# A change to a kernel

A Trainium2 kernel in Tile for eight cores. Each change is traced through the code before it is run; then its result is given, and at the end why.

## The inputs

From the reference program:

~~~python
kernel_name = 'mk_macaron_d2_jaxref_r8_3435a4'
~~~

The reference program's inputs, by name, type and shape, before any split over the cores:

~~~text
L0_attn_x: bfloat16 [16, 256, 128]
L0_attn_wq: bfloat16 [128, 1024]
L0_attn_wk_down: bfloat16 [128, 64]
L0_attn_wv_down: bfloat16 [128, 64]
L0_attn_wk_up: bfloat16 [32, 128]
L0_attn_wv_up: bfloat16 [32, 128]
L0_attn_wo: bfloat16 [1024, 128]
L0_ffn_router_w: bfloat16 [8, 128]
L0_ffn_expert_fc: bfloat16 [8, 128, 512]
L0_ffn_expert_proj: bfloat16 [8, 128, 512]
L1_attn_Wq: bfloat16 [128, 128]
L1_attn_Wk: bfloat16 [128, 32]
L1_attn_Wv: bfloat16 [128, 32]
L1_attn_Wo: bfloat16 [128, 128]
L1_ffn_router_w: bfloat16 [32, 128]
L1_ffn_router_bias: bfloat16 [32]
L1_ffn_gate_w: bfloat16 [32, 128, 128]
L1_ffn_up_w: bfloat16 [32, 128, 128]
L1_ffn_down_w: bfloat16 [32, 128, 128]
L1_ffn_sgate_w: bfloat16 [512, 128]
L1_ffn_sup_w: bfloat16 [512, 128]
L1_ffn_sdown_w: bfloat16 [128, 512]
~~~

## The kernel

This version passes the check below.

~~~python
import math
import ml_dtypes
import numpy as np
import concourse.bass as bass
import concourse.tile as tile
from concourse import mybir
from concourse.kernels.custom_comms.mesh import tile_mesh_allgather_device
BF = mybir.dt.bfloat16
NPBF = ml_dtypes.bfloat16
F32 = mybir.dt.float32
ALU = mybir.AluOpType
ACTF = mybir.ActivationFunctionType
AX = mybir.AxisListType
T = 256
NSEQ = 2
def input_shard_spec():
    return {"L0_attn_x": (("core_a", "core_b", "hbm"), None, None)}
def _tables():
    D, H, G = 128, 16, 4
    hd = D // H
    inv = 1.0 / 10000.0 ** (np.arange(0, D, 2, dtype=np.float32) / D)
    ang = np.arange(T, dtype=np.float32)[:, None] * inv[None, :]
    angk = ang[:, : hd // 2]
    d = np.arange(D)
    cq = np.cos(ang)[:, d // 2].T
    sq = np.sin(ang)[:, d // 2].T
    ck = np.cos(angk)[:, (d % hd) // 2].T
    sk = np.sin(angk)[:, (d % hd) // 2].T
    rope = np.stack([cq, sq, ck, sk], axis=1).astype(np.float32)
    p = np.arange(128)
    ident = np.eye(128, dtype=np.float32)
    NEG = -1.0e30
    row_mask = np.where(p[None, :] <= p[:, None], 0.0, NEG)
    col_mask = row_mask.T
    sel = np.zeros((128, 4, 128), np.float32)
    for j in range(4):
        sel[(p % 32) == j, j, :] = -1.0
    base = np.concatenate([ident, row_mask, col_mask, -ident], axis=1).astype(NPBF)
    sel = sel.reshape(128, -1).astype(NPBF)
    cols = np.zeros((128, 12), np.float32)
    for j in range(4):
        cols[:, j] = ((p // 8) % 4 == j).astype(np.float32)
        cols[:, 8 + j] = (p // 32 == j).astype(np.float32)
    return rope.reshape(128, -1), base, sel, cols
NPB = 8
BIAS = 10000.0
GS = ((0, 1, 2, 3),)
GSS = ((0, 1), (2, 3))
PRI = {
    "_ub": -300, "attn0.0.1.a": -3021, "attn0.0.1.b": -16897, "attn0.1.1.a": -12029,
    "attn0.1.1.b": 22923, "attn1.0.1.a": -19368, "attn1.0.1.b": -51723, "attn1.1.1.a": -5167,
    "attn1.1.1.b": 25690, "ffn0.0.1.a": 11780, "ffn0.0.1.b": -3353, "ffn0.0.2.a": 10280,
    "ffn0.0.2.b": -18390, "ffn0.1.1.a": -8486, "ffn0.1.1.b": -2016, "ffn0.1.2.a": -14696,
    "ffn0.1.2.b": -23477, "ffn1.0.1.a": -3689, "ffn1.0.1.b": -21677, "ffn1.0.2.a": 32892,
    "ffn1.0.2.b": 18056, "ffn1.1.1.a": -22771, "ffn1.1.1.b": -29905, "ffn1.1.2.a": 36918,
    "ffn1.1.2.b": 441,
}
SEM = 185.0
TICK = 3413.3
LAT = {
    ("PE", "DVE"): 196.0, ("PE", "ACT"): 197.0, ("ACT", "DVE"): 152.0, ("DVE", "ACT"): 130.0,
    ("DVE", "POOL"): 155.0, ("POOL", "DVE"): 80.0, ("ACT", "POOL"): 180.0, ("DVE", "PE"): 176.0,
    ("ACT", "PE"): 180.0, ("POOL", "PE"): 180.0, ("DVE", "DVE"): 110.0, ("ACT", "ACT"): 110.0,
    ("POOL", "POOL"): 101.0, ("PE", "PE"): 0.0,
}
ENGS = ("PE", "DVE", "ACT", "POOL", "SP")
class _Ref:
    def __init__(self, lt, box, chain):
        self.lt, self.box, self.chain = lt, box, chain
    def _add(self, name, a, k):
        return _Ref(self.lt, self.box, self.chain + [(name, a, k)])
    def __getitem__(self, i):
        return self._add("__getitem__", (i,), {})
    def rearrange(self, *a, **k):
        return self._add("rearrange", a, k)
    def unsqueeze(self, *a):
        return self._add("unsqueeze", a, {})
    def to_broadcast(self, *a):
        return self._add("to_broadcast", a, {})
    def resolve(self):
        o = self.lt.real()
        for name, a, k in self.chain:
            o = getattr(o, name)(*a, **k)
        return o
class _LT:
    def __init__(self, pool, shape, dt, name, tag=None):
        self.pool, self.shape, self.dt, self.name, self.tag = pool, shape, dt, name, tag or name
        self.acc = []
        self.tile = None
        self.users = 0
    def real(self):
        if self.tile is None:
            kw = {"tag": self.tag} if self.tag != self.name else {}
            self.tile = self.pool.pool.tile(self.shape, self.dt, name=self.name, **kw)
        return self.tile
    def __getitem__(self, idx):
        t = idx if isinstance(idx, tuple) else (idx,)
        box = []
        for d, n in enumerate(self.shape):
            i = t[d] if d < len(t) else slice(None)
            if isinstance(i, int):
                box.append((i, i + 1))
            else:
                a = 0 if i.start is None or i.step not in (None, 1) else i.start
                b = n if i.stop is None else i.stop
                box.append((a, b))
        if self.pool.psum:
            box = [(0, n) for n in self.shape]
        return _Ref(self, tuple(box), [("__getitem__", (idx,), {})])
class _Pool:
    def __init__(self, pool, bufs, psum=False):
        self.pool, self.bufs, self.psum = pool, bufs, psum
    def tile(self, shape, dt, name, tag=None):
        return _LT(self, shape, dt, name, tag)
def _hit(a, b):
    return all(x0 < y1 and y0 < x1 for (x0, x1), (y0, y1) in zip(a, b))
class _Op:
    __slots__ = ("alts", "deps", "succ", "lts", "fn", "table", "mode", "rel", "prio", "n", "fin", "eng", "left", "tail", "bias", "label", "pair", "via", "src", "tmp")
class _Rec:
    def __init__(self, nc):
        self.nc, self.ops, self.cur, self.bias, self.label, self.count = nc, [], None, 0.0, None, {}
    def stage(self, name, s):
        k = (name, s)
        self.count[k] = self.count.get(k, 0) + 1
        self.label = f"{name}.{s}.{self.count[k]}.a"
    def part(self):
        self.label = self.label[:-1] + "b"
    def op(self, alts, writes, reads, fn, table=None, mode=128, rel=0.0, tail=0.0):
        if self.cur is not None:
            self.cur[0].extend(writes)
            self.cur[1].extend(reads)
            self.cur[2].append(fn)
            return
        o = _Op()
        o.alts, o.table, o.mode, o.rel, o.tail = alts, table, mode, rel, tail
        o.fn = fn
        o.n = len(self.ops)
        o.pair = o.via = o.src = o.tmp = None
        o.bias = self.bias
        o.label = self.label
        deps, o.lts = set(), set()
        for r in reads:
            if isinstance(r, _Ref):
                for (p, box, w) in r.lt.acc:
                    if w and _hit(box, r.box):
                        deps.add(p)
        for r in writes:
            for (p, box, w) in r.lt.acc:
                if _hit(box, r.box):
                    deps.add(p)
        for r, w in [(r, False) for r in reads if isinstance(r, _Ref)] + [(r, True) for r in writes]:
            if r.lt not in o.lts:
                o.lts.add(r.lt)
                r.lt.users += 1
            r.lt.acc.append((o, r.box, w))
        deps.discard(o)
        o.deps = deps
        o.succ = []
        for d in deps:
            d.succ.append(o)
        self.ops.append(o)
        return o
    def pair(self, key, tmp, src, ucost, ufn, out, reads, direct, dfn, via, vfn):
        u = self.op([("ACT", ucost)], [tmp], [src], lambda e: ufn(e) if e == "ACT" else None)
        h = self.op(via, [out], [tmp, src] + reads, lambda e: vfn(e) if u.eng == "ACT" else dfn(e))
        u.pair, u.via, u.src, u.tmp = h, (key, direct, via), src.lt, tmp.lt
    def group(self, cost, mode=128, rel=0.0):
        return _Group(self, cost, mode, rel)
class _Group:
    def __init__(self, rec, cost, mode, rel):
        self.rec, self.cost, self.mode, self.rel = rec, cost, mode, rel
    def __enter__(self):
        self.rec.cur = ([], [], [])
    def __exit__(self, *a):
        w, r, fns = self.rec.cur
        self.rec.cur = None
        def fn(eng):
            return [f(eng) for f in fns][-1]
        self.rec.op([("PE", self.cost)], w, r, fn, mode=self.mode, rel=self.rel)
def _schedule(ops, table_pen=600.0, window=60.0, pri=PRI):
    for o in reversed(ops):
        c = min(x for _, x in o.alts) + o.tail
        o.prio = c + max((q.prio + SEM for q in o.succ), default=0.0)
        o.left = len(o.deps)
    free = {e: 0.0 for e in ENGS}
    slots = {}
    usesleft = {}
    alts = {}
    lts = {}
    tick = {}
    base = {}
    table, mode = [None], [128]
    ready = [o for o in ops if o.left == 0]
    order = []
    def pe_time(t, c, o):
        w = 0.5 if o.mode == 32 else 1.0
        work, x = c, t
        marks = []
        while work > 1e-6:
            i = int(x // TICK)
            sp = 1.625
            if tick.get(i - 1, 0.0) >= 3060:
                sp = 1.0 if tick.get(i - 2, 0.0) >= 3060 else 0.8125
            room = (i + 1) * TICK - x
            d = min(room, work * sp)
            marks.append((i, d / sp * 256.0 / 131.0 * w))
            work -= d / sp
            x += max(d, 1e-3)
        return x - t, marks
    while ready:
        cands = []
        for o in ready:
            s_t = 0.0
            ok = True
            need = {}
            olts = lts.get(o, o.lts)
            nop = False
            if o.pair is not None:
                key, direct, via = o.via
                if free["DVE"] - max(free["ACT"], max([d.fin for d in o.deps])) < pri.get(key, 600.0):
                    nop = True
                    olts = olts - {o.tmp}
            for lt in olts:
                if lt in usesleft:
                    continue
                key = (id(lt.pool), lt.tag)
                need[key] = need.get(key, 0) + 1
                sl = slots.setdefault(key, [0.0] * lt.pool.bufs)
                if len(sl) < need[key]:
                    ok = False
                    break
                s_t = max(s_t, sorted(sl)[need[key] - 1])
            if not ok:
                continue
            bo = None
            for eng, cost in [("NOP", 0.0)] if nop else alts.get(o, o.alts):
                t = base.get((o, eng))
                if t is None:
                    t = o.rel
                    for d in o.deps:
                        lat = LAT.get((d.eng, eng), SEM if eng != "NOP" and d.eng != "NOP" else 0.0)
                        t = max(t, d.fin + lat)
                    base[o, eng] = t
                t = max(t, s_t, free.get(eng, 0.0))
                sel = t
                c = cost
                if eng == "ACT" and o.table and table[0] != o.table:
                    c += 1283.0
                    sel += table_pen
                if eng == "PE":
                    if o.mode // 100 != mode[0] // 100:
                        sel += 60.0
                f = sel + c
                if bo is None or f < bo[0]:
                    bo = (f, sel, t, eng, c)
            cands.append((bo[1], bo, o))
        if not cands:
            raise RuntimeError("no candidate")
        tmin = min(c[0] for c in cands)
        pick = None
        for sel, bo, o in cands:
            if sel <= tmin + window:
                k = o.prio + o.bias + pri.get(o.label, 0.0)
                if pick is None or k > pick[0]:
                    pick = (k, bo, o)
        _, (f, sel, t, eng, c), o = pick
        if eng == "PE":
            c, marks = pe_time(t, c, o)
            for i, n in marks:
                tick[i] = tick.get(i, 0.0) + n
            if o.mode // 100 != mode[0] // 100:
                c += 109.0
            mode[0] = o.mode
        o.eng, o.fin = eng, t + c + o.tail
        if eng != "NOP":
            free[eng] = t + c
        if eng == "ACT" and o.table:
            table[0] = o.table
        olts = lts.get(o, o.lts)
        if eng == "NOP":
            olts = olts - {o.tmp}
            lts[o.pair] = o.pair.lts - {o.tmp}
            alts[o.pair] = o.via[1]
        for lt in olts:
            if lt not in usesleft:
                sl = slots[(id(lt.pool), lt.tag)]
                sl.sort()
                sl.pop(0)
                usesleft[lt] = lt.users
                lt.last = 0.0
        if o.pair is not None and eng == "ACT":
            lts[o.pair] = o.pair.lts - {o.src}
            usesleft[o.src] -= 1
        for lt in olts:
            usesleft[lt] -= 1
            lt.last = max(lt.last, o.fin)
            if usesleft[lt] == 0:
                slots[(id(lt.pool), lt.tag)].append(lt.last + SEM)
        ready.remove(o)
        order.append((t, o))
        for q in o.succ:
            q.left -= 1
            if q.left == 0:
                ready.append(q)
    assert len(order) == len(ops)
    return order
def kernel(tc: tile.TileContext, ins: dict, outs: list) -> None:
    from contextlib import ExitStack
    with ExitStack() as ctx:
        _body(ctx, tc, ins, outs)
def _body(ctx, tc, ins, outs):
    nc = tc.nc
    ctx.enter_context(nc.allow_low_precision(reason="bf16 activations"))
    W = ctx.enter_context(tc.sbuf_pool(name="w", bufs=1))
    S = ctx.enter_context(tc.sbuf_pool(name="s", bufs=1))
    R = ctx.enter_context(tc.sbuf_pool(name="r", bufs=4))
    R2 = ctx.enter_context(tc.sbuf_pool(name="r2", bufs=2))
    PB = ctx.enter_context(tc.psum_pool(name="pb", bufs=NPB))
    DR = ctx.enter_context(tc.tile_pool(name="dr", bufs=1, space=bass.MemoryType.DRAM))
    rope_np, base_np, sel_np, cols_np = _tables()
    d_rope = nc.inline_tensor(rope_np, name="rope_tab")
    d_base = nc.inline_tensor(base_np, name="base_tab")
    d_sel = nc.inline_tensor(sel_np, name="sel_tab")
    d_cols = nc.inline_tensor(cols_np, name="cols_tab")
    def wt(shape, name, dt=BF):
        return W.tile(shape, dt, name=name)
    xb = wt([128, NSEQ, 2, 128], "xb")
    nc.sync.dma_start(out=xb[:, 0], in_=ins["L0_attn_x"][0].rearrange("(b p) d -> p b d", p=128))
    base = wt([128, 512], "base")
    nc.scalar.dma_start(out=base[:], in_=d_base[:, :])
    ident = base[:, 0:128]
    rmask = base[:, 128:256]
    cmask = base[:, 256:384]
    nident = base[:, 384:512]
    rw0 = wt([8, 128], "rw0")
    nc.sync.dma_start(out=rw0[:], in_=ins["L0_ffn_router_w"][:, :])
    fc = wt([128, 8, 512], "fc")
    for q in range(2):
        nc.sync.dma_start(out=fc[:, 2 * q : 2 * q + 2, :], in_=ins["L0_ffn_expert_fc"][2 * q : 2 * q + 2].rearrange("e d h -> d e h"))
    nc.scalar.dma_start(out=xb[:, 1], in_=ins["L0_attn_x"][1].rearrange("(b p) d -> p b d", p=128))
    prT = wt([128, 4, 1024], "prT")
    nc.sync.dma_start_transpose(out=prT[:], in_=ins["L0_ffn_expert_proj"].rearrange("e d h -> (e d) h"))
    nc.sync.dma_start(out=fc[:, 4:8, :], in_=ins["L0_ffn_expert_fc"][4:8].rearrange("e d h -> d e h"))
    wqT = wt([128, 8, 128], "wqT")
    nc.sync.dma_start_transpose(out=wqT[:], in_=ins["L0_attn_wq"][:, :])
    wkuT = wt([128, 1, 32], "wkuT")
    nc.sync.dma_start_transpose(out=wkuT[:], in_=ins["L0_attn_wk_up"][:, :])
    wvuT = wt([128, 1, 32], "wvuT")
    nc.sync.dma_start_transpose(out=wvuT[:], in_=ins["L0_attn_wv_up"][:, :])
    gT = wt([128, 32, 128], "gT")
    uT = wt([128, 32, 128], "uT")
    dT = wt([128, 32, 128], "dT")
    sgT = wt([128, 4, 128], "sgT")
    suT = wt([128, 4, 128], "suT")
    sdT = wt([128, 4, 128], "sdT")
    nc.sync.dma_start_transpose(
        out=sgT[:].rearrange("p a b -> p (a b)").unsqueeze(1), in_=ins["L1_ffn_sgate_w"][:, :]
    )
    nc.sync.dma_start_transpose(
        out=suT[:].rearrange("p a b -> p (a b)").unsqueeze(1), in_=ins["L1_ffn_sup_w"][:, :]
    )
    nc.sync.dma_start_transpose(out=sdT[:], in_=ins["L1_ffn_sdown_w"][:, :])
    for h in range(2):
        for t_, k_ in ((gT, "L1_ffn_gate_w"), (uT, "L1_ffn_up_w"), (dT, "L1_ffn_down_w")):
            nc.sync.dma_start_transpose(
                out=t_[:, 16 * h : 16 * h + 16, :].rearrange("p a b -> p (a b)").unsqueeze(1),
                in_=ins[k_][16 * h : 16 * h + 16].rearrange("e a b -> (e a) b"),
            )
    ones1 = wt([1, 128], "ones1")
    nc.vector.memset(ones1[:], 1.0)
    mhalf = wt([128, 2], "mhalf", F32)
    nc.vector.memset(mhalf[:], -0.5)
    VEC, POOLE, ACTE = nc.vector, nc.gpsimd, nc.scalar
    ENG = {"DVE": nc.vector, "POOL": nc.gpsimd, "ACT": nc.scalar}
    rec = _Rec(nc)
    W, S, R, R2 = _Pool(W, 1), _Pool(S, 1), _Pool(R, 4), _Pool(R2, 2)
    PB = _Pool(PB, NPB, True)
    def rz(x):
        return x.resolve() if isinstance(x, _Ref) else x
    def mm(out, lhsT, rhs, **kw):
        reads = [lhsT, rhs] + ([] if kw["start"] else [])
        rec.op([("PE", 0)], [out], reads, lambda e: nc.tensor.matmul(rz(out), lhsT=rz(lhsT), rhs=rz(rhs), **kw))
    def tp(out, in_, idt):
        rec.op([("PE", 0)], [out], [in_], lambda e: nc.tensor.transpose(rz(out), rz(in_), idt))
    def E(alts, name, out, *ins_, table=None, extra=(), rel=0.0, tail=0.0, **kw):
        if isinstance(alts, (int, float)):
            alts = [("DVE", alts)]
        kref = [v for v in kw.values() if isinstance(v, _Ref)]
        writes = [out] + list(extra)
        reads = [x for x in list(ins_) + kref if isinstance(x, _Ref) and x not in writes]
        def fn(e):
            k2 = {k: rz(v) for k, v in kw.items()}
            return getattr(ENG[e], name)(rz(out), *[rz(x) for x in ins_], **k2)
        rec.op(alts, writes, reads, fn, table=table, rel=rel, tail=tail)
    def copy(cost, out, in_, act=None):
        alts = ([("DVE", cost)] if cost else []) + ([("ACT", act)] if act else [])
        def fn(e):
            if e == "ACT":
                return nc.scalar.copy(rz(out), rz(in_))
            return nc.vector.tensor_copy(rz(out), rz(in_))
        rec.op(alts, [out], [in_], fn)
    def G(cost, mode=128, rel=0.0):
        return rec.group(cost, mode, rel)
    def pm():
        return PB.tile([128, 512], F32, name="pm", tag="pb")
    def pmb():
        return PB.tile([128, 1024], BF, name="pmb", tag="pb")
    def pb():
        return PB.tile([128, 2, T], F32, name="pb")
    def ld(name, shape, src, rel, dt=BF, dst=None):
        lt = W.tile(shape, dt, name=name)
        full = lt[tuple(slice(None) for _ in shape)]
        o = dst(full) if dst else full
        rec.op([("POOL", 531)], [full], [], lambda e: nc.gpsimd.dma_start(out=rz(o), in_=src), rel=rel, tail=2500.0)
        return full
    rec.bias = -1e6
    sel_f = ld("sel", [128, 512], d_sel[:, :], 9000.0)
    sel = sel_f[:, 0:512].rearrange("p (j k) -> p j k", j=4)
    cols = ld("cols", [128, 12], d_cols[:, :], 9000.0, dt=F32)
    wkd = ld("wkd", [128, 64], ins["L0_attn_wk_down"][:, :], 9000.0)
    wvd = ld("wvd", [128, 64], ins["L0_attn_wv_down"][:, :], 9000.0)
    wo0 = ld("wo0", [128, 8, 128], ins["L0_attn_wo"].rearrange("(h p) d -> p h d", p=128), 9000.0)
    rw1 = ld("rw1", [32, 128], ins["L1_ffn_router_w"][:, :], 30000.0)
    rb1 = ld("rb1", [1, 32], ins["L1_ffn_router_bias"][:].unsqueeze(0), 30000.0)
    wq1 = ld("wq1", [128, 128], ins["L1_attn_Wq"][:, :], 40000.0)
    wk1 = ld("wk1", [128, 32], ins["L1_attn_Wk"][:, :], 40000.0)
    wv1 = ld("wv1", [128, 32], ins["L1_attn_Wv"][:, :], 40000.0)
    wo1 = ld("wo1", [128, 128], ins["L1_attn_Wo"][:, :], 40000.0)
    rope = ld("rope", [128, 4, T], d_rope[:, :], 40000.0, dst=lambda r: r.rearrange("p a b -> p (a b)"))
    rec.bias = 0.0
    M256, M128 = 131.0, 66.0
    rw0T = W.tile([128, 8], BF, name="rw0T")
    t = pmb()
    with G(66, rel=3500.0):
        tp(t[:, 0:8], rw0[:], ident[0:8, 0:8])
    copy(75, rw0T[:, :], t[:, 0:8])
    xr = [[S.tile([128, 128], F32, name=f"xr{s}_{b}") for b in range(2)] for s in range(2)]
    wqe = W.tile([128, 2, 128], BF, name="wqe")
    woe = W.tile([128, 2, 128], BF, name="woe")
    wkr = W.tile([128, 2, 4, 32], BF, name="wkr")
    rw1T = W.tile([128, 32], BF, name="rw1T")
    wqs = W.tile([128, 128], BF, name="wqs")
    wkrep = W.tile([128, 4, 4, 8], BF, name="wkrep")
    wkreps = W.tile([128, 4, 4, 8], BF, name="wkreps")
    def prep():
        t = pm()
        with G(200, rel=20000.0):
            for h in range(8):
                mm(t[:, h * 32 : (h + 1) * 32], wqT[:, h, :], wkuT[:, 0, :], start=True, stop=True)
        copy(330, wqe[:, :, :].rearrange("p a b -> p (a b)"), t[:, 0:256])
        t = pm()
        with G(700, rel=20000.0):
            for h in range(8):
                j, k = h % 4, h // 4
                mm(t[32 * j : 32 * j + 32, k * 128 : (k + 1) * 128], wvuT[:, 0, :], wo0[:, h, :], start=True, stop=True)
        copy(330, woe[:, :, :].rearrange("p a b -> p (a b)"), t[:, 0:256])
        E(200, "tensor_copy", wkr[:, :, :, :], wkd.rearrange("p (k l) -> p k l", k=2).unsqueeze(2).to_broadcast([128, 2, 4, 32]), rel=15000.0)
        t = pmb()
        with G(66, rel=20000.0):
            tp(t[:, 0:32], rw1, ident[0:32, 0:32])
        copy(100, rw1T[:, :], t[:, 0:32])
        a = wq1.rearrange("p (i two) -> p i two", two=2)
        b = wqs[:, :].rearrange("p (i two) -> p i two", two=2)
        PV = [("DVE", 100), ("POOL", 200)]
        E(PV, "tensor_scalar", b[:, :, 0:1], a[:, :, 1:2], -1.0, None, op0=ALU.mult, rel=36000.0)
        E(PV, "tensor_copy", b[:, :, 1:2], a[:, :, 0:1], rel=36000.0)
        k4 = wk1.rearrange("p (g i) -> p g i", g=4)
        for j in range(4):
            E(PV, "tensor_copy", wkrep[:, :, j, :], k4, rel=36000.0)
        a = wkrep[:, :, :, :].rearrange("p g j (i two) -> p (g j i) two", two=2)
        b = wkreps[:, :, :, :].rearrange("p g j (i two) -> p (g j i) two", two=2)
        E(PV, "tensor_scalar", b[:, :, 0:1], a[:, :, 1:2], -1.0, None, op0=ALU.mult)
        E(PV, "tensor_copy", b[:, :, 1:2], a[:, :, 0:1])
    marks = {}
    def layernorm_T(s):
        st = R.tile([128, 2, 6], F32, name="st")
        mv = R.tile([128, 2, 2], F32, name="mv")
        for b in range(2):
            E(202, "bn_stats", st[:, b, :], xr[s][b][:, :])
            E(75, "bn_aggr", mv[:, b, :], st[:, b, :])
        rs = R.tile([128, 2], F32, name="rs")
        E([("DVE", 70)], "tensor_scalar", rs[:, :], mv[:, :, 1], 1e-5, None, op0=ALU.add)
        rs2 = R.tile([128, 2], F32, name="rs2")
        def pw(e):
            marks["pool"] = nc.gpsimd.tensor_tensor(rz(rs2[:, :]), rz(rs[:, :]), mhalf[:], op=ALU.pow)
            return marks["pool"]
        rec.op([("POOL", 664)], [rs2[:, :]], [rs[:, :]], pw)
        xn = R.tile([128, 2, 128], BF, name="xn")
        for b in range(2):
            E([("DVE", 256), ("POOL", 763)], "tensor_scalar", xn[:, b, :], xr[s][b][:, :], mv[:, b, 0:1], rs2[:, b : b + 1], op0=ALU.subtract, op1=ALU.mult)
        t = pmb()
        for b in range(2):
            with G(66):
                tp(t[:, b * 128 : (b + 1) * 128], xn[:, b, :], ident)
        xT = R.tile([128, T], BF, name="xT")
        copy(198, xT[:, :], t[:, 0:T], act=264)
        return xT
    def residual(s, b, ps, scale):
        x = xr[s][b][:, :]
        def fn(e):
            return nc.vector.scalar_tensor_tensor(rz(x), rz(ps), scale, rz(x), op0=ALU.mult, op1=ALU.add)
        rec.op([("DVE", 202)], [x], [ps], fn)
    def ffn0(s):
        rec.stage('ffn0', s)
        xT = layernorm_T(s)
        lg = pm()
        for b in range(2):
            with G(30):
                mm(lg[:, b * 8 : b * 8 + 8], xT[:, b * 128 : (b + 1) * 128], rw0T[:, :], start=True, stop=True)
        mx = R.tile([128, 2], F32, name="mx0")
        lv = lg[:, 0:16].rearrange("p (b e) -> p b e", b=2)
        E(85, "tensor_reduce", mx[:, :], lv, axis=AX.X, op=ALU.max)
        mk = R.tile([128, 2, 8], BF, name="mk0")
        E(85, "tensor_tensor", mk[:, :, :], lv, mx[:, :].unsqueeze(2).to_broadcast([128, 2, 8]), op=ALU.is_ge)
        xe = R2.tile([128, 8, T], BF, name="xe")
        for q in range(4):
            ps = pb()
            with G(2 * M256, rel=9000.0):
                for i in range(2):
                    e = 2 * q + i
                    for b in range(2):
                        mm(ps[:, i, b * 128 : (b + 1) * 128], mk[:, b, e : e + 1].to_broadcast([128, 128]), ident, start=True, stop=True)
            E(598, "tensor_tensor", xe[:, 2 * q : 2 * q + 2, :], ps[:, :, :], xT[:, :].unsqueeze(1).to_broadcast([128, 2, T]), op=ALU.mult)
        rec.part()
        acc = PB.tile([128, 512], F32, name="acc", tag="pb")[:, 0:256].rearrange("p (b d) -> p b d", b=2)
        n = 0
        for e in range(8):
            for hp in range(2):
                ps = pb()
                with G(2 * M256, rel=9000.0):
                    for i in range(2):
                        hb = hp * 2 + i
                        mm(ps[:, i, :], fc[:, e, hb * 128 : (hb + 1) * 128], xe[:, e, :], start=True, stop=True)
                r = R.tile([128, 2, T], BF, name="r0")
                h2 = R.tile([128, 2, T], BF, name="h0")
                def relu(eng, r=r, ps=ps):
                    if eng == "ACT":
                        return nc.scalar.activation(rz(r[:, :, :]), rz(ps[:, :, :]), ACTF.Relu)
                    return nc.vector.tensor_scalar(rz(r[:, :, :]), rz(ps[:, :, :]), 0.0, None, op0=ALU.max)
                rec.op([("ACT", 478), ("DVE", 598)], [r[:, :, :]], [ps[:, :, :]], relu)
                def sq(eng, r=r, h2=h2):
                    if eng == "ACT":
                        return nc.scalar.activation(rz(h2[:, :, :]), rz(r[:, :, :]), ACTF.Square)
                    return ENG[eng].tensor_tensor(rz(h2[:, :, :]), rz(r[:, :, :]), rz(r[:, :, :]), op=ALU.mult)
                rec.op([("DVE", 335), ("POOL", 1107), ("ACT", 522)], [h2[:, :, :]], [r[:, :, :]], sq)
                with G(4 * M128, rel=12000.0):
                    for i in range(2):
                        hb = hp * 2 + i
                        for b in range(2):
                            mm(
                                acc[:, b, :], h2[:, i, b * 128 : (b + 1) * 128], prT[:, hb, e * 128 : (e + 1) * 128],
                                start=(n == 0 and i == 0 and b == 0), stop=(n == 15 and i == 1), skip_group_check=True,
                            )
                n += 1
        for b in range(2):
            residual(s, b, acc[:, b, :], 0.5)
    SC0 = 128.0 ** -0.5
    def attn0(s):
        rec.stage('attn0', s)
        xT = layernorm_T(s)
        ql = R2.tile([128, 2, T], BF, name="ql")
        kl = R2.tile([128, 2, T], BF, name="kl")
        ps = pb()
        with G(2 * M256):
            for k in range(2):
                mm(ps[:, k, :], wkr[:, k, :, :].rearrange("p a b -> p (a b)"), xT[:, :], start=True, stop=True)
        copy(598, kl[:, :, :], ps[:, :, :], act=478)
        ps = pb()
        with G(2 * M256):
            for k in range(2):
                mm(ps[:, k, :], wqe[:, k, :], xT[:, :], start=True, stop=True)
        copy(598, ql[:, :, :], ps[:, :, :], act=478)
        kz = R2.tile([128, 4, 2, T], BF, name="kz")
        for j in range(4):
            E([("DVE", 263), ("POOL", 1420)], "tensor_scalar", kz[:, j, :, :], kl[:, :, :], cols[:, 8 + j : 9 + j], None, op0=ALU.mult)
        va = R2.tile([128, 2, 2, 33], BF, name="va")
        E([("POOL", 150)], "memset", va[:, :, :, 32:33], 1.0)
        ps = pm()
        for b in range(2):
            with G(35):
                mm(ps[:, b * 64 : (b + 1) * 64], xT[:, b * 128 : (b + 1) * 128], wvd, start=True, stop=True)
        copy(198, va[:, :, :, 0:32], ps[:, 0:128].rearrange("p (b k l) -> p b k l", b=2, k=2), act=160)
        mx = R2.tile([128, 2, 8], BF, name="mx8")
        for qb in range(2):
            nk = 128 * (qb + 1)
            for j in range(4):
                ps = pb()
                with G(2 * M128 * (qb + 1) + M256):
                    for k in range(2):
                        mm(
                            ps[:, k, 0:nk], ql[:, k, qb * 128 : qb * 128 + 128], kz[:, j, k, 0:nk],
                            start=(k == 0), stop=False, skip_group_check=True,
                        )
                    mm(
                        ps[:, :, qb * 128 : qb * 128 + 128], ident, rmask.unsqueeze(1).to_broadcast([128, 2, 128]),
                        start=False, stop=True, skip_group_check=True,
                    )
                E(65 + nk * 2 / 0.96, "tensor_reduce", mx[:, qb, 2 * j : 2 * j + 2], ps[:, :, 0:nk], axis=AX.X, op=ALU.max)
        rec.part()
        P = R2.tile([128, 4096], BF, name="P0", tag="P")
        def pv(j, k, a, b):
            if k is None:
                return P[:, j * 768 : (j + 1) * 768].rearrange("p (k t) -> p k t", k=2)[:, :, a:b]
            o = j * 768 + k * 384
            return P[:, o + a : o + b]
        for kb in range(2):
            q0 = kb * 128
            nq = T - q0
            off = 0 if kb == 0 else 256
            for j in range(4):
                ps = pb()
                with G((4 * M256 if kb == 0 else 4 * M128) + M256):
                    for k in range(2):
                        mm(
                            ps[:, k, 0:nq], kz[:, j, k, q0 : q0 + 128], ql[:, k, q0:T],
                            start=(k == 0), stop=False, skip_group_check=True,
                        )
                        for qb in range(kb, 2):
                            mm(
                                ps[:, k, (qb - kb) * 128 : (qb - kb) * 128 + 128],
                                mx[:, qb, 2 * j + k : 2 * j + k + 1].to_broadcast([128, 128]), nident,
                                start=False, stop=False, skip_group_check=True,
                            )
                    mm(
                        ps[:, :, 0:128], ident, cmask.unsqueeze(1).to_broadcast([128, 2, 128]),
                        start=False, stop=True, skip_group_check=True,
                    )
                E([("ACT", 51 + 2 * nq / 1.2)], "activation", pv(j, None, off, off + nq), ps[:, :, 0:nq], ACTF.Exp, table="exp", scale=SC0)
        for qb in range(2):
            y = pm()
            yv = y[:, 0:264].rearrange("p (h l) -> p h l", h=8)
            with G(28 * 8 * (qb + 1)):
                for h in range(8):
                    j, k = h % 4, h // 4
                    for kb in range(qb + 1):
                        off = (0 if kb == 0 else 256) + (qb - kb) * 128
                        mm(yv[:, h, :], pv(j, k, off, off + 128), va[:, kb, k, :], start=(kb == 0), stop=(kb == qb))
            rc = R.tile([128, 8], F32, name="rc0")
            E(115, "reciprocal", rc[:, :], yv[:, :, 32])
            yn = R.tile([128, 8, 32], BF, name="yn0")
            E(335, "tensor_tensor", yn[:, :, :], yv[:, :, 0:32], rc[:, :].unsqueeze(2).to_broadcast([128, 8, 32]), op=ALU.mult)
            t = pmb()
            with G(132):
                for k in range(2):
                    tp(t[:, k * 128 : (k + 1) * 128], yn[:, 4 * k : 4 * k + 4, :].rearrange("p a b -> p (a b)"), ident)
            yT = R.tile([128, 2, 128], BF, name="yT0")
            copy(198, yT[:, :, :], t[:, 0:256].rearrange("p (a b) -> p a b", a=2), act=264)
            o = pm()
            with G(132):
                for k in range(2):
                    mm(o[:, 0:128], yT[:, k, :], woe[:, k, :], start=(k == 0), stop=(k == 1))
            residual(s, qb, o[:, 0:128], 1.0)
    def ffn1(s, last):
        rec.stage('ffn1', s)
        xT = layernorm_T(s)
        lg = pm()
        for b in range(2):
            with G(50):
                mm(lg[:, b * 32 : b * 32 + 32], xT[:, b * 128 : (b + 1) * 128], rw1T[:, :], start=True, stop=False)
                mm(lg[:, b * 32 : b * 32 + 32], ones1[:], rb1, start=False, stop=True)
        ls = R.tile([128, 2, 32], F32, name="ls")
        copy(131, ls[:, :, :], lg[:, 0:64].rearrange("p (b e) -> p b e", b=2))
        m8 = R.tile([128, 2, 8], F32, name="m8")
        nm = R.tile([128, 2], F32, name="nm")
        ex = R.tile([128, 2, 32], F32, name="ex")
        z = R.tile([128, 2], F32, name="z")
        se = R.tile([128, 2, 32], F32, name="se")
        s4 = R.tile([128, 2], F32, name="s4")
        for b in range(2):
            E(102, "max", m8[:, b, :], ls[:, b, :])
        E(70, "tensor_scalar", nm[:, :], m8[:, :, 0], -0.5, None, op0=ALU.mult)
        for b in range(2):
            E([("ACT", 213)], "activation", ex[:, b, :], ls[:, b, :], ACTF.Tanh, bias=nm[:, b : b + 1], scale=0.5)
        dn = R.tile([128, 2, 32], F32, name="dn")
        E(100, "tensor_scalar", dn[:, :, :], ex[:, :, :], -1.0, 1.0, op0=ALU.mult, op1=ALU.add)
        E(469, "reciprocal", dn[:, :, :], dn[:, :, :])
        for b in range(2):
            E(102, "scalar_tensor_tensor", ex[:, b, :], ex[:, b, :], 1.0, dn[:, b, :], op0=ALU.add, op1=ALU.mult, accum_out=z[:, b : b + 1], extra=(z[:, b : b + 1],))
            E(163, "scalar_tensor_tensor", se[:, b, :], ls[:, b, :], m8[:, b, 3:4], ex[:, b, :], op0=ALU.is_ge, op1=ALU.mult, accum_out=s4[:, b : b + 1], extra=(s4[:, b : b + 1],))
        den = R.tile([128, 2], F32, name="den")
        E(71, "scalar_tensor_tensor", den[:, :], z[:, :], 1e-12, s4[:, :], op0=ALU.mult, op1=ALU.max)
        rd = R.tile([128, 2], F32, name="rd")
        E(81, "reciprocal", rd[:, :], den[:, :])
        sb16 = R.tile([128, 2, 32], BF, name="sb16")
        E(135, "tensor_tensor", sb16[:, :, :], se[:, :, :], rd[:, :].unsqueeze(2).to_broadcast([128, 2, 32]), op=ALU.mult)
        t = pmb()
        for b in range(2):
            with G(66):
                tp(t[0:32, b * 128 : (b + 1) * 128], sb16[:, b, :], ident)
        sT = R.tile([32, T], BF, name="sT")
        copy(198, sT[:, :], t[0:32, 0:T], act=264)
        dsc = _Pool(DR, 1).tile([32, T], BF, name=f"dsc{s}_{last}")
        rec.op([("SP", 60)], [dsc[:, :]], [sT[:, :]], lambda e: nc.sync.dma_start(out=rz(dsc[:, :]), in_=rz(sT[:, :])), tail=2000.0)
        sbc = R2.tile([128, 32, T], BF, name="sbc")
        for q in range(4):
            src = dsc[8 * q : 8 * q + 8, :].rearrange("e t -> (e t)").unsqueeze(0).to_broadcast([128, 8 * T])
            dst = sbc[:, 8 * q : 8 * q + 8, :]
            rec.op([("SP", 60)], [dst], [src], lambda e, dst=dst, src=src: nc.sync.dma_start(out=rz(dst.rearrange("p e t -> p (e t)")), in_=rz(src)), tail=2400.0 + 300 * q)
        rec.part()
        acc = PB.tile([128, 512], F32, name="acc", tag="pb")[:, 0:256].rearrange("p (b d) -> p b d", b=2)
        units = [("s", i) for i in range(2)] + [("e", i) for i in range(16)]
        if last:
            dsx = _Pool(DR, 1).tile([T, 128], F32, name=f"dsx{s}")
            xrp = S.tile([128, 2, 128], F32, name=f"xrp{s}")
            for b in range(2):
                rec.op(
                    [("SP", 60)], [dsx[b * 128 : (b + 1) * 128, :]], [xr[s][b][:, :]],
                    lambda e, b=b: nc.sync.dma_start(out=rz(dsx[b * 128 : (b + 1) * 128, :]), in_=rz(xr[s][b][:, :])), tail=2200.0,
                )
            rec.op(
                [("SP", 60)], [xrp[:, :, :]], [dsx[:, :]],
                lambda e: nc.sync.dma_start(out=rz(xrp[:, :, :]), in_=rz(dsx[:, :].rearrange("(p i) d -> p i d", i=2))), tail=2400.0,
            )
        for n, (kind, i) in enumerate(units):
            g_w, u_w, d_w = (sgT, suT, sdT) if kind == "s" else (gT, uT, dT)
            pg = pb()
            with G(2 * M256, rel=34000.0):
                for c in range(2):
                    mm(pg[:, c, :], g_w[:, 2 * i + c, :], xT[:, :], start=True, stop=True)
            sg = R.tile([128, 2, T], BF, name="sg")
            E([("ACT", 478)], "activation", sg[:, :, :], pg[:, :, :], ACTF.Silu, table="silu")
            pu = pb()
            with G(2 * M256, rel=34000.0):
                for c in range(2):
                    mm(pu[:, c, :], u_w[:, 2 * i + c, :], xT[:, :], start=True, stop=True)
            h = R.tile([128, 2, T], BF, name="h1")
            ub = R.tile([128, 2, T], BF, name="ub")
            def ufn(e, ub=ub, pu=pu):
                return nc.scalar.copy(rz(ub[:, :, :]), rz(pu[:, :, :]))
            def dfn(e, h=h, pu=pu, sg=sg):
                return nc.vector.tensor_tensor(rz(h[:, :, :]), rz(pu[:, :, :]), rz(sg[:, :, :]), op=ALU.mult)
            def vfn(e, h=h, ub=ub, sg=sg):
                return ENG[e].tensor_tensor(rz(h[:, :, :]), rz(ub[:, :, :]), rz(sg[:, :, :]), op=ALU.mult)
            rec.pair(
                "_ub", ub[:, :, :], pu[:, :, :], 478.0, ufn, h[:, :, :], [sg[:, :, :]],
                [("DVE", 602.0)], dfn, [("DVE", 335.0), ("POOL", 1107.0)], vfn,
            )
            if kind == "e":
                hw = R.tile([128, 2, T], BF, name="hw")
                E([("DVE", 335), ("POOL", 1107)], "tensor_tensor", hw[:, :, :], h[:, :, :], sbc[:, 2 * i : 2 * i + 2, :], op=ALU.mult)
            else:
                hw = h
            with G(4 * M128, rel=34000.0):
                for c in range(2):
                    for b in range(2):
                        mm(
                            acc[:, b, :], hw[:, c, b::2] if last else hw[:, c, b * 128 : (b + 1) * 128], d_w[:, 2 * i + c, :],
                            start=(n == 0 and c == 0 and b == 0), stop=(n == len(units) - 1 and c == 1), skip_group_check=True,
                        )
        for b in range(2):
            if last:
                def fin(e, b=b):
                    return nc.vector.scalar_tensor_tensor(
                        rz(mine[s][:, b * 128 : (b + 1) * 128]), rz(acc[:, b, :]), 0.5, rz(xrp[:, b, :]), op0=ALU.mult, op1=ALU.add
                    )
                rec.op([("DVE", 202)], [mine[s][:, b * 128 : (b + 1) * 128]], [acc[:, b, :], xrp[:, b, :]], fin)
            else:
                residual(s, b, acc[:, b, :], 0.5)
    SC1 = 1.0 / math.sqrt(128.0)
    def attn1(s):
        rec.stage('attn1', s)
        xT = layernorm_T(s)
        qT = R2.tile([128, T], BF, name="qT")
        kT = R2.tile([128, T], BF, name="kT")
        for dst, wa, wb, c0 in (
            (kT, wkrep[:, :, :, :].rearrange("p a b c -> p (a b c)"), wkreps[:, :, :, :].rearrange("p a b c -> p (a b c)"), 2),
            (qT, wq1, wqs[:, :], 0),
        ):
            ps = pb()
            with G(2 * M256):
                mm(ps[:, 0, :], wa, xT[:, :], start=True, stop=True)
                mm(ps[:, 1, :], wb, xT[:, :], start=True, stop=True)
            tm = R.tile([128, 2, T], BF, name="rtmp")
            E(602, "tensor_tensor", tm[:, :, :], ps[:, :, :], rope[:, c0 : c0 + 2, :], op=ALU.mult)
            E([("DVE", 202), ("POOL", 623)], "tensor_tensor", dst[:, :], tm[:, 0, :], tm[:, 1, :], op=ALU.add)
        K = R2.tile([128, 4, T], BF, name="K1")
        for j in range(4):
            E([("DVE", 196), ("POOL", 894)], "tensor_scalar", K[:, j, :], kT[:, :], cols[:, j : j + 1], None, op0=ALU.mult)
        va = R2.tile([128, 2, 4, 9], BF, name="va1")
        E([("POOL", 150)], "memset", va[:, :, :, 8:9], 1.0)
        ps = pm()
        for b in range(2):
            with G(30):
                mm(ps[:, b * 32 : (b + 1) * 32], xT[:, b * 128 : (b + 1) * 128], wv1, start=True, stop=True)
        copy(131, va[:, :, :, 0:8], ps[:, 0:64].rearrange("p (b k l) -> p b k l", b=2, k=4), act=110)
        mneg = R2.tile([128, 2, 128], BF, name="mneg")
        E([("POOL", 241)], "memset", mneg[:, :, :], 0.0)
        for qb in range(2):
            for jp in range(2):
                for gs in GSS:
                    pss = {g: pb() for g in gs}
                    with G(2 * M256 + 60, mode=32 if len(gs) == 2 else 33):
                        for jj in range(2):
                            for g in gs:
                                mm(
                                    pss[g][:, jj, :], qT[32 * g : 32 * g + 32, qb * 128 : qb * 128 + 128],
                                    K[32 * g : 32 * g + 32, 2 * jp + jj, :], start=True, stop=True,
                                )
                    for g in gs:
                        E(598, "tensor_reduce", mneg[:, qb, 32 * g + 2 * jp : 32 * g + 2 * jp + 2], pss[g][:, :, :], axis=AX.X, op=ALU.max)
        t = pmb()
        for qb in range(2):
            with G(66):
                tp(t[:, qb * 128 : (qb + 1) * 128], mneg[:, qb, :], ident)
        mT = R2.tile([128, T], BF, name="mT")
        copy(198, mT[:, :], t[:, 0:T], act=264)
        rec.part()
        y = PB.tile([128, 512], F32, name="y1", tag="pb")
        yv = [y[:, 256 * q : 256 * q + 144].rearrange("p (h l) -> p h l", h=16) for q in range(2)]
        for jp in range(2):
            P = R2.tile([128, 4096], BF, name="P1", tag="P")
            for kb in range(2):
                for gs in GS:
                    pss = {g: pb() for g in gs}
                    with G(4 * M256 + 60, mode=32 if len(gs) == 2 else 33):
                        for jj in range(2):
                            j = 2 * jp + jj
                            for g in gs:
                                mm(
                                    pss[g][:, jj, :], K[32 * g : 32 * g + 32, j, kb * 128 : kb * 128 + 128],
                                    qT[32 * g : 32 * g + 32, :], start=True, stop=False,
                                )
                            for g in gs:
                                mm(
                                    pss[g][:, jj, :], sel[32 * g : 32 * g + 32, j, :], mT[32 * g : 32 * g + 32, :],
                                    start=False, stop=True,
                                )
                    for g in gs:
                        o = (kb * 4 + g) * 512
                        E([("ACT", 478)], "activation", P[:, o : o + 512].rearrange("p (j t) -> p j t", j=2), pss[g][:, :, :], ACTF.Exp, table="exp", scale=SC1)
            for qb in range(2):
                with G(27 * 16):
                    for g in range(4):
                        for jj in range(2):
                            hh = 4 * g + 2 * jp + jj
                            for kb in range(2):
                                o = (kb * 4 + g) * 512 + jj * 256 + qb * 128
                                mm(yv[qb][:, hh, :], P[:, o : o + 128], va[:, kb, g, :], start=(kb == 0), stop=(kb == 1))
        for qb in range(2):
            rc = R.tile([128, 16], F32, name="rc1")
            E(165, "reciprocal", rc[:, :], yv[qb][:, :, 8])
            yn = R.tile([128, 16, 8], BF, name="yn1")
            E(202, "tensor_tensor", yn[:, :, :], yv[qb][:, :, 0:8], rc[:, :].unsqueeze(2).to_broadcast([128, 16, 8]), op=ALU.mult)
            t = pmb()
            with G(66):
                tp(t[:, 0:128], yn[:, :, :].rearrange("p a b -> p (a b)"), ident)
            yT = R.tile([128, 128], BF, name="yT1")
            copy(131, yT[:, :], t[:, 0:128], act=160)
            o = pm()
            with G(66):
                mm(o[:, 0:128], yT[:, :], wo1, start=True, stop=True)
            residual(s, qb, o[:, 0:128], 1.0)
    every = S.tile([128, NSEQ, 8, T], BF, name="every")
    mine = [S.tile([128, T], BF, name=f"mine{s}") for s in range(2)]
    for s in range(2):
        rec.bias = BIAS if s == 0 else 0.0
        for b in range(2):
            E([("DVE", 135), ("POOL", 230)], "tensor_copy", xr[s][b][:, :], xb[:, s, b, :], rel=2200.0 + 1500 * s)
        if s == 1:
            prep()
        ffn0(s)
        if s == 0:
            pass
    for s in range(2):
        rec.bias = BIAS if s == 0 else 0.0
        attn0(s)
        ffn0(s)
        ffn1(s, 0)
        attn1(s)
        ffn1(s, 1)
    order = _schedule(rec.ops)
    ET = mybir.EngineType
    with tc.manual_schedule(engines={ET.PE, ET.DVE, ET.Activation, ET.Pool}):
        for i, (t0, o) in enumerate(order):
            o.fn(o.eng)
    tc.hold_ready_signals([list(range(8))], behind=marks["pool"].ins)
    ev = every.real()
    for s in range(2):
        tile_mesh_allgather_device(
            tc, ev[:, s], mine[s].real()[:], "R p f -> S p R f", replica_groups=[list(range(8))]
        )
        dst = outs[0].rearrange("(r s) (p i) d -> s p r (i d)", s=2, i=2)[s]
        for q, eng in ((0, nc.sync), (1, nc.scalar)):
            eng.dma_start(out=dst[:, 4 * q : 4 * q + 4, :], in_=ev[:, s, 4 * q : 4 * q + 4, :])
~~~

## The check

Each version is built for the chip and then run in the instruction-level simulator with its race detector on. The run must end, and the outputs must be finite and agree with the reference within bounds. A version can fail by a data race, a semaphore race, a deadlock, NaN or inf, wrong values, a read of memory that it has not written, or a refusal by the build. The simulator fills memory that was never written with NaN and refuses most reads of bytes that still belong to an earlier tile. Tile gives a tile its slot at its first write; tiles of one tag take their slots in the order in which the code first writes them, while other ready work may be reordered; a deadlock over slots is found when the kernel is built.

## Change 1, to the kernel above

~~~diff
--- before.py
+++ after.py
@@ -45,6 +45,7 @@
 NPB = 8
 BIAS = 10000.0
 GS = ((0, 1, 2, 3),)
+MXP = ((2, 6, 10), (2, 5, 8, 11, 13))
 GSS = ((0, 1), (2, 3))
 PRI = {
     "_ub": -300, "attn0.0.1.a": -3021, "attn0.0.1.b": -16897, "attn0.1.1.a": -12029,
@@ -515,7 +516,7 @@
         xe = R2.tile([128, 8, T], BF, name="xe")
         for q in range(4):
             ps = pb()
-            with G(2 * M256, rel=9000.0):
+            with G(2 * M256):
                 for i in range(2):
                     e = 2 * q + i
                     for b in range(2):
@@ -527,7 +528,7 @@
         for e in range(8):
             for hp in range(2):
                 ps = pb()
-                with G(2 * M256, rel=9000.0):
+                with G(2 * M256, rel=6500.0 if e < 2 else 7500.0):
                     for i in range(2):
                         hb = hp * 2 + i
                         mm(ps[:, i, :], fc[:, e, hb * 128 : (hb + 1) * 128], xe[:, e, :], start=True, stop=True)
@@ -570,9 +571,6 @@
             for k in range(2):
                 mm(ps[:, k, :], wqe[:, k, :], xT[:, :], start=True, stop=True)
         copy(598, ql[:, :, :], ps[:, :, :], act=478)
-        kz = R2.tile([128, 4, 2, T], BF, name="kz")
-        for j in range(4):
-            E([("DVE", 263), ("POOL", 1420)], "tensor_scalar", kz[:, j, :, :], kl[:, :, :], cols[:, 8 + j : 9 + j], None, op0=ALU.mult)
         va = R2.tile([128, 2, 2, 33], BF, name="va")
         E([("POOL", 150)], "memset", va[:, :, :, 32:33], 1.0)
         ps = pm()
@@ -583,14 +581,18 @@
         mx = R2.tile([128, 2, 8], BF, name="mx8")
         for qb in range(2):
             nk = 128 * (qb + 1)
-            for j in range(4):
-                ps = pb()
-                with G(2 * M128 * (qb + 1) + M256):
-                    for k in range(2):
+            pss = [pb() for _ in range(4)]
+            with G(2 * M128 * (qb + 1) + 60, mode=33):
+                for k in range(2):
+                    for j in range(4):
+                        r = slice(32 * j, 32 * j + 32)
                         mm(
-                            ps[:, k, 0:nk], ql[:, k, qb * 128 : qb * 128 + 128], kz[:, j, k, 0:nk],
+                            pss[j][:, k, 0:nk], ql[r, k, qb * 128 : qb * 128 + 128], kl[r, k, 0:nk],
                             start=(k == 0), stop=False, skip_group_check=True,
                         )
+            for j in range(4):
+                ps = pss[j]
+                with G(M256):
                     mm(
                         ps[:, :, qb * 128 : qb * 128 + 128], ident, rmask.unsqueeze(1).to_broadcast([128, 2, 128]),
                         start=False, stop=True, skip_group_check=True,
@@ -607,14 +609,20 @@
             q0 = kb * 128
             nq = T - q0
             off = 0 if kb == 0 else 256
-            for j in range(4):
-                ps = pb()
-                with G((4 * M256 if kb == 0 else 4 * M128) + M256):
-                    for k in range(2):
+            pss = [pb() for _ in range(4)]
+            with G((2 * M256 if kb == 0 else 2 * M128) + 60, mode=33):
+                rec.cur[1].append(mx[:, kb:2, :])
+                for k in range(2):
+                    for j in range(4):
+                        r = slice(32 * j, 32 * j + 32)
                         mm(
-                            ps[:, k, 0:nq], kz[:, j, k, q0 : q0 + 128], ql[:, k, q0:T],
+                            pss[j][:, k, 0:nq], kl[r, k, q0 : q0 + 128], ql[r, k, q0:T],
                             start=(k == 0), stop=False, skip_group_check=True,
                         )
+            for j in range(4):
+                ps = pss[j]
+                with G((2 * M256 if kb == 0 else 2 * M128) + M256):
+                    for k in range(2):
                         for qb in range(kb, 2):
                             mm(
                                 ps[:, k, (qb - kb) * 128 : (qb - kb) * 128 + 128],
@@ -785,6 +793,7 @@
         copy(131, va[:, :, :, 0:8], ps[:, 0:64].rearrange("p (b k l) -> p b k l", b=2, k=4), act=110)
         mneg = R2.tile([128, 2, 128], BF, name="mneg")
         E([("POOL", 241)], "memset", mneg[:, :, :], 0.0)
+        nb = 0
         for qb in range(2):
             for jp in range(2):
                 for gs in GSS:
@@ -797,7 +806,18 @@
                                     K[32 * g : 32 * g + 32, 2 * jp + jj, :], start=True, stop=True,
                                 )
                     for g in gs:
-                        E(598, "tensor_reduce", mneg[:, qb, 32 * g + 2 * jp : 32 * g + 2 * jp + 2], pss[g][:, :, :], axis=AX.X, op=ALU.max)
+                        dst = mneg[:, qb, 32 * g + 2 * jp : 32 * g + 2 * jp + 2]
+                        nb += 1
+                        if nb in MXP[s]:
+                            m1 = R.tile([128, 2, T], BF, name="m1")
+                            m2 = R.tile([128, 2, 128], BF, name="m2")
+                            m3 = R.tile([128, 2, 64], BF, name="m3")
+                            copy(None, m1[:, :, :], pss[g][:, :, :], act=478)
+                            E([("POOL", 590)], "tensor_tensor", m2[:, :, :], m1[:, :, 0:128], m1[:, :, 128:256], op=ALU.max)
+                            E([("POOL", 330)], "tensor_tensor", m3[:, :, :], m2[:, :, 0:64], m2[:, :, 64:128], op=ALU.max)
+                            E(200, "tensor_reduce", dst, m3[:, :, :], axis=AX.X, op=ALU.max)
+                        else:
+                            E(598, "tensor_reduce", dst, pss[g][:, :, :], axis=AX.X, op=ALU.max)
         t = pmb()
         for qb in range(2):
             with G(66):
~~~

### Trace

1. The hunks in order.
 - A constant `MXP` gives, per sequence, which of 16 reductions take a new path.
 - `ffn0`: the `xe` group loses `rel=9000.0`, and the `fc` group gets 6500 or 7500.
 - `attn0`: the tile `kz` (tag "kz", R2) and its four multiplies go.
 - `attn0` scores for the maxima: four `pb` tiles per `qb`, filled by 32-row matmuls on `ql[r]` and `kl[r]`; the `rmask` matmul moves into its own group.
 - `attn0` scores for the exponentials: the same split, with `mx` appended to the group's reads.
 - `attn1`: a counter `nb`, tiles `m1`, `m2`, `m3` in R, one ACT copy, two POOL maxima and a short DVE reduce.

2. Do the `rel` values carry any correctness? `_schedule` uses `t = o.rel` only as an estimated start time. `fc` is written by `nc.sync.dma_start(out=fc[...])` and is an ordinary Tile tile, so the matmul's wait on that DMA comes from access tracking. A group picked earlier sits on PE until the data lands. `xe` reads `mk`, `ident` and `xT`, all tracked. Only timing moves.

3. Is the arithmetic without `kz` equal? The removed line multiplied `kl` by `cols[:, 8 + j]`, which is 1 where `p // 32 == j`. A 128-row contraction with the rest zeroed equals the contraction over rows 32j to 32j+31, which is `r = slice(32 * j, 32 * j + 32)`. For j=0 the rows are 0:32, for j=2 64:96, for j=3 96:128. Both operands take the same `r`, so their start partitions agree. `kl` and `ql` are written whole by `copy(598, ...)` before these reads, and `_Ref` boxes (32j, 32j+32) intersect those writes. No read of the name `kz` remains; `cols` is still read in `attn1`.

4. Written bits for the maxima, qb=0. `nk` is 128. The order is k=0 with j=0..3, then k=1 with j=0..3. `pss[j]` is [128, 2, 256] fp32, 2048 bytes, one bank each. k=0 carries `start=True` and clears its own bank, then writes columns 0:128. k=1 has `start=False`; its columns 256:384 have clear bits after the k=0 clear, so they are overwritten. The `rmask` matmul then adds to `ps[:, :, 0:128]`, whose bits are set. At qb=1, `nk` is 256 and the mask covers 128:256 of each half, again written. The reduce reads `0:nk`, all written. No clear can hit another open group, because the four banks differ.

5. The same for the exponentials. kb=0: `nq` is 256, keys 0:128, queries 0:256. The `mx` terms for qb=0 and 1 add at columns 0:128 and 128:256 with column index `2 * j + k`; `cmask` adds at 0:128. kb=1: `nq` is 128, one `mx` term at 0:128. Everything that accumulates lands on written columns, and Exp reads `0:nq`. Offsets into `pv` did not change.

6. Can row tiles collide in a bank? The Trainium skill's PSUM page says different row tiles may not access one bank at the same time, and that software must prevent it. Inside the new group, row tile j writes only `pss[j]`, and the second visit at k=1 is the same row tile in the same bank. The following full-height matmul into `pss[0]` is different: it uses all four row groups, including the one that still may be finishing. The skill's tensor engine page says MATMULs start and complete in program order, and the measured collision is between different row tiles of one tiling mode. A full-height matmul streams through the very rows of tile j, so it is not a separate tile running beside it. The last small matmul, k=1 j=3, writes `pss[3]`, three mask groups away from its next writer. This closes, with slight doubt over the mixed heights.

7. Does the recorder keep the split group in order? The mask group lists `ps` as a write, and PSUM boxes are widened to the full tile, so `_hit` makes it depend on the row-tile group. The reduce and Exp depend on both. `rec.cur[1].append(mx[:, kb:2, :])` runs inside the `with`, where `cur` is a tuple of lists, so the append is legal. It makes the group wait for the reduces that wrote those `mx` rows, and adds one counted user to `mx`.

8. Slots of tag "pb": 8 banks, and one op now needs four at once. `need[key]` counts to 4 and the op is skipped unless `len(sl) >= 4`. Once taken, the banks of the maxima drain through mask and reduce, which need no further bank; `mx` takes its slot at the first reduce. The four of the exponentials drain through `activation` into `P`, tag "P" with two slots. Could both `P` slots belong to the other sequence's `attn1` while eight banks are held here? In the old text eight single-bank groups, each reading `mx`, could hold the same eight banks, so the wait set is not new in kind, only coarser. Waiting for `mx` keeps the banks unclaimed before the maxima are done. Whether the greedy order enters that corner cannot be fully hand-simulated; it would end in `RuntimeError("no candidate")`. Sequence 0 is favoured by `BIAS`, which makes the corner less likely. This remains the open risk.

9. Does emission order itself create a slot cycle? A slot returns to `slots` only when `usesleft` reaches 0, that is, when all users have been emitted. Each first write therefore follows every user of the tile it replaces, and in-order queues cannot cross.

10. The new maximum path. `nb` runs 1 to 16 per call; `MXP[0]` selects 2, 6, 10 and `MXP[1]` 2, 5, 8, 11, 13. `copy(None, ..., act=478)` yields only ("ACT", 478), so ACT reads PSUM and writes SBUF `m1`, fully 2×256. POOL reads `m1` halves 0:128 and 128:256 into `m2`, then `m2` halves into `m3`, 2×64; GpSimd sees no PSUM. DVE reduces `m3` to two columns of `dst`. Rounding to bf16 is monotone, so maximum after rounding equals rounding after maximum, and `mneg` is bf16 anyway: same values.

11. Writers and lifetimes there. `dst` is a `_Ref` bound per iteration and passed as an argument, so no closure sees a later one. Its write overlaps the memset's box, which orders it after POOL's zero fill. `m1` is released by the first POOL op, `m2` by the second, `m3` by the reduce: a chain with no back edge across four slots each. m2 to m3 on POOL works on the same partitions, and Tile tracks the access.

12. Space: `m1`, `m2`, `m3` take 4 × (1024 + 512 + 256) = 7168 bytes per partition; `kz` gave back 2 × 4096 = 8192. The total falls by 1024.

13. Weighing: no value, written-bit, operand or space fault was found. The riskiest new access is the full-height accumulate onto a bank just written by 32-row tiles, closed by one bank per `pss[j]` and in-order matmul completion. What remains is the greedy scheduler running out of candidates with four-bank requests. The forecast is a pass.

Verdict before the run: it passes the check (chance of passing: 83 in 100).

### Result

The version was refused by the build.

~~~text
AssertionError: tensor_tensor on nc.gpsimd: max with in0 dt.bfloat16, in1 dt.bfloat16 and out dt.bfloat16 has no Pool-engine datapath: with a floating-point out the Pool engine runs only pow, or add, subtract and mult on floating-point inputs (neuron-cc: NCC_IBIR766 "the Pool engine only supports pow/add/subtract/mult for float TensorTensor", or NCC_IXCG966 / NCC_IXCG083 when in0 is a 32- or 64-bit integer); use nc.vector.tensor_tensor
~~~

## Trying a fix

The message refuses a `tensor_tensor` on `nc.gpsimd` whose op is max and whose `in0`, `in1` and `out` are bf16: with a floating-point out that engine runs only pow, add, subtract and mult. The change set this off with the two lines that write `m2` and `m3`. Both offer only "POOL", so for every `nb` in `MXP[s]` `E` resolves to `nc.gpsimd.tensor_tensor(..., op=ALU.max)`. The first such op emitted, likely an `m2` one, stops the build. A repair needs an engine that can take this maximum; the message names `nc.vector`. Moving both lines there keeps the ACT copy to `m1` and the halving before the short reduce. The other printed POOL `tensor_tensor` alternatives are pow, mult or add, so only these two lines need mending.

~~~diff
--- before.py
+++ after.py
@@ -814,6 +814,6 @@
                             m3 = R.tile([128, 2, 64], BF, name="m3")
                             copy(None, m1[:, :, :], pss[g][:, :, :], act=478)
-                            E([("POOL", 590)], "tensor_tensor", m2[:, :, :], m1[:, :, 0:128], m1[:, :, 128:256], op=ALU.max)
-                            E([("POOL", 330)], "tensor_tensor", m3[:, :, :], m2[:, :, 0:64], m2[:, :, 64:128], op=ALU.max)
+                            E(202, "tensor_tensor", m2[:, :, :], m1[:, :, 0:128], m1[:, :, 128:256], op=ALU.max)
+                            E(135, "tensor_tensor", m3[:, :, :], m2[:, :, 0:64], m2[:, :, 64:128], op=ALU.max)
                             E(200, "tensor_reduce", dst, m3[:, :, :], axis=AX.X, op=ALU.max)
                         else:
~~~

Both maxima now go out on DVE, reading bf16 SBUF tiles that start at partition 0, so the refused form is gone; values, tiles and space stay the same. The message came from emission, after `_schedule` had found an order. New costs change that greedy order, so the four-bank requests could still run out of candidates. The mix of 32-row and full-height matmuls in one bank is the second risk. Both risks look small. Chance of passing: 84 in 100.

The patched version passed the check.

The run confirms that the build takes the maxima on DVE and that the four-bank groups of `attn0` schedule and run; it was not run on a chip. The patch cures the fault for the check. It gives up Pool's share: DVE now runs two maxima and a short reduce where it ran one `tensor_reduce`. Reducing `m1[:, :, :]` directly on DVE is another place to mend; no run tested that.

## Why change 1 failed

The deciding rule comes from the message: a float `tensor_tensor` on Pool has no max. Before the change no maximum was offered to Pool. In `attn1` each one was the DVE `tensor_reduce` straight from PSUM, and the `ALU.max` of `relu` goes to DVE, with ACT running `ACTF.Relu` instead. The Pool alternatives of `tensor_tensor` carried only `ALU.pow`, `ALU.mult` or `ALU.add`.

On a chip. The build refuses this version, so no program exists and nothing reaches a chip.

The trace in hindsight. Step 10 went wrong. It followed the two Pool lines and checked only that "GpSimd sees no PSUM" and that the bf16 maximum gives the same values. That the Pool engine has a max for bf16 `tensor_tensor` was assumed. The printed code gave a warning: every Pool `tensor_tensor` of the passing kernel uses `ALU.pow`, `ALU.mult` or `ALU.add`, so max was a new operation for it on that engine. The exact list needs the builder's rule, which the code does not print. The engine table of the Trainium skill's page "GPSIMD Engine Reference" sends "Elementwise add/mul/max" to VectorE, but for speed.

Step 13 repeats the error with "no value, written-bit, operand or space fault was found" and ranks a matmul as the riskiest access.

The recounts hold: 7168 bytes added against 8192 freed. The corner left open in step 8 lies in code that the patched version keeps, and `_schedule` found an order there too. The accumulate of step 6 is kept as well and passed the simulator. The value argument of step 10 also holds, and it is what lets the same maxima run on DVE.

To carry over. When a change moves an elementwise step to `nc.gpsimd`, check the ALU operation and dtypes against what Pool accepts as well as the operand's memory: with a floating-point out, a `tensor_tensor` there takes only pow, or add, subtract and mult on floating-point inputs.
